# A change to a kernel

A Trainium2 kernel in Tile for eight cores. Each change is traced through the code before it is run; then its result is given, and at the end why.

## The inputs

From the reference program:

~~~python
kernel_name = 'mk_adaln_d1_jaxref_r4_f00bca'
~~~

The reference program's inputs, by name, type and shape, before any split over the cores:

~~~text
L0_attn_x: bfloat16 [4, 1024, 256]
L0_attn_rms_scale: bfloat16 [256]
L0_attn_split_scale: bfloat16 [256]
L0_attn_W_K: bfloat16 [256, 512]
L0_attn_W_ugg: bfloat16 [256, 1536]
L0_attn_W_out: bfloat16 [512, 256]
L0_ffn_Wg: bfloat16 [256, 8]
L0_ffn_bg: bfloat16 [8]
L0_ffn_W1: bfloat16 [8, 256, 1024]
L0_ffn_b1: bfloat16 [8, 1024]
L0_ffn_W2: bfloat16 [8, 1024, 256]
L0_ffn_b2: bfloat16 [8, 256]
L0_c: bfloat16 [4, 256]
L0_wmod: bfloat16 [256, 1536]
~~~

## The kernel

This version passes the check below.

~~~python
import concourse.bass as bass
import concourse.tile as tile
from concourse import mybir
from concourse.libnrt import (
    PhysicalAddress,
    get_dma_mask_from_physical,
    logical_to_physical_core_id,
)
from concourse.masks import make_identity, make_upper_triangular
AF = mybir.ActivationFunctionType
ALU = mybir.AluOpType
BF = mybir.dt.bfloat16
F32 = mybir.dt.float32
U32 = mybir.dt.uint32
ET = mybir.EngineType
P = 128
T = 4
D = 256
NE = 8
I32 = mybir.dt.int32
GROUPS = [(0, 2), (2, 1), (3, 1)]
CAPS = {3: 224, 4: 160, 5: 128, 6: 128, 7: 112}
LOADS = [0, 1, 3, 4, 5, 6, 7, 2]
def input_shard_spec():
    return {
        "L0_attn_x": (("core_a", "core_b"), "hbm", None),
        "L0_c": (("core_a", "core_b"), None),
    }
def _route(arm, src_rank, dst_rank):
    base = arm.logical - arm.logical % 8
    s = logical_to_physical_core_id(base + src_rank, arm.node_id_4)
    d = logical_to_physical_core_id(base + dst_rank, arm.node_id_4)
    pa = PhysicalAddress.from_phys(d)
    return pa.pnc, pa.rid, get_dma_mask_from_physical(s, d)
def kernel(tc: tile.TileContext, ins: dict, outs: list) -> None:
    nc = tc.nc
    out = outs[0]
    chip = [list(range(8))]
    with (
        tc.tile_pool(name="sb", bufs=1) as sb,
        tc.tile_pool(name="wk", bufs=3) as wk,
        tc.tile_pool(name="ps", bufs=8, space=bass.MemoryType.PSUM) as psp,
    ):
        def bank(shape, dt=F32):
            return psp.tile(shape, dt, name="bank", tag="bank")
        cins = [sb.tile([P, 1], F32, name=f"cin{j}") for j in range(4)]
        allr = sb.tile([P, 8, T, D], BF, name="allr")
        for j in range(4):
            nc.vector.memset(cins[j][:], 0.0)
        cT = sb.tile([P, 2], BF, name="cT")
        nc.sync.dma_start(out=cT[:], in_=ins["L0_c"][0, :].rearrange("(k p) -> p k", p=P))
        mhalf = sb.tile([P, 4], F32, name="mhalf")
        nc.vector.memset(mhalf[:], -0.5)
        junk0 = sb.tile([P, 1], F32, name="junk0")
        nc.scalar.activation(junk0[:], mhalf[:, 0:1], AF.Sigmoid)
        x = sb.tile([P, T, D], BF, name="x")
        xv = ins["L0_attn_x"][0].rearrange("(t p) d -> p t d", p=P)
        wmod = sb.tile([P, 2, 6 * D], BF, name="wmod")
        wmv = ins["L0_wmod"][:, :].rearrange("(k p) n -> p k n", p=P)
        nc.sync.dma_start(out=x[:, 0:2], in_=xv[:, 0:2])
        nc.scalar.dma_start(out=wmod[:, :, 0:512], in_=wmv[:, :, 0:512])
        nc.sync.dma_start(out=x[:, 2:4], in_=xv[:, 2:4])
        ident = sb.tile([P, P], BF, name="ident")
        make_identity(nc, ident[:])
        tri = sb.tile([P, P], BF, name="tri")
        make_upper_triangular(nc, tri[:], diag=False)
        iotaf = sb.tile([P, 512], F32, name="iotaf")
        nc.gpsimd.iota(iotaf[:], [[1, 512]], base=0, channel_multiplier=0, allow_small_or_imprecise_dtypes=True)
        pidx = sb.tile([P, 1], F32, name="pidx")
        nc.gpsimd.iota(pidx[:], [[0, 1]], base=0, channel_multiplier=1, allow_small_or_imprecise_dtypes=True)
        bgB = sb.tile([P, NE], BF, name="bgB")
        nc.scalar.dma_start(out=bgB[:], in_=ins["L0_ffn_bg"][:].unsqueeze(0).to_broadcast([P, NE]))
        stg = sb.tile([4, P], BF, name="stg")
        nc.scalar.dma_start(out=stg[0:2, :], in_=ins["L0_attn_rms_scale"][:].rearrange("(k p) -> k p", p=P))
        nc.scalar.dma_start(out=stg[2:4, :], in_=ins["L0_attn_split_scale"][:].rearrange("(k p) -> k p", p=P))
        atp = tc.tile_pool(name="at", bufs=1)
        at = atp.__enter__()
        wk_ = [at.tile([P, 2, 512], BF, name=f"watt{i}") for i in range(4)]
        uggv = ins["L0_attn_W_ugg"][:, :].rearrange("(k p) n -> p k n", p=P)
        nc.sync.dma_start(out=wk_[0][:], in_=ins["L0_attn_W_K"][:, :].rearrange("(k p) n -> p k n", p=P))
        nc.sync.dma_start(out=wk_[2][:], in_=uggv[:, :, 512:1024])
        nc.sync.dma_start(out=wk_[1][:], in_=uggv[:, :, 0:512])
        wmod2 = sb.tile([P, 2, 1024], BF, name="wmod2")
        nc.sync.dma_start(out=wmod2[:], in_=wmv[:, :, 512:1536])
        nc.sync.dma_start(out=wk_[3][:], in_=uggv[:, :, 1024:1536])
        wout = at.tile([P, 4, D], BF, name="wout")
        nc.sync.dma_start(out=wout[:], in_=ins["L0_attn_W_out"][:, :].rearrange("(k p) n -> p k n", p=P))
        wg = sb.tile([P, 2, NE], BF, name="wg")
        nc.sync.dma_start(out=wg[:], in_=ins["L0_ffn_Wg"][:, :].rearrange("(k p) n -> p k n", p=P))
        b2 = sb.tile([NE, D], BF, name="b2")
        nc.sync.dma_start(out=b2[:], in_=ins["L0_ffn_b2"][:, :])
        b1 = sb.tile([NE, 1024], BF, name="b1")
        nc.sync.dma_start(out=b1[:], in_=ins["L0_ffn_b1"][:, :])
        w1 = [sb.tile([P, 2, 1024], BF, name=f"w1_{e}") for e in range(NE)]
        w2 = [sb.tile([P, 8, D], BF, name=f"w2_{e}") for e in range(NE)]
        bgF = sb.tile([P, NE], F32, name="bgF")
        nc.vector.tensor_copy(bgF[:], bgB[:])
        bgv = sb.tile([P, NE], F32, name="bgv")
        ordi = sb.tile([P, NE], U32, name="ordi")
        nc.vector.max_with_indices(bgv[:], ordi[:], bgF[:])
        ordF = sb.tile([P, NE], F32, name="ordF")
        nc.vector.tensor_copy(ordF[:], ordi[:])
        w1v = ins["L0_ffn_W1"].rearrange("e (k p) f -> p e k f", p=P)
        w2v = ins["L0_ffn_W2"].rearrange("e (k p) f -> p e k f", p=P)
        eidx = {}
        def expert(q):
            if q not in eidx:
                eidx[q] = nc.values_load(ordi[0:1, q : q + 1], engines=[ET.SP], min_val=0, max_val=NE - 1)
            return eidx[q]
        def load_w1(q):
            return nc.sync.dma_start(out=w1[q][:], in_=w1v[:, bass.ds(expert(q), 1)].squeeze(1))
        def load_w2(q):
            return nc.sync.dma_start(out=w2[q][:], in_=w2v[:, bass.ds(expert(q), 1)].squeeze(1))
        for q in LOADS[:3]:
            load_w1(q)
            load_w2(q)
        def after(dma, on):
            info = mybir.DependencyInfo(mybir.DependencyClass.Sync, mybir.DependencyReason.DATA)
            tc.add_manual_dep(dma.ins, on.ins.name, info, reason="carry goes first")
        with tc.collective(replica_groups=chip, shared_outs=[c[:] for c in cins] + [allr[:]], sems=4 + len(GROUPS)) as cc:
            for arm in tc.SwitchCoreId([ET.Pool]):
                if arm.logical % 2 == 1:
                    _, _, m = _route(arm, arm.logical % 8 - 1, arm.logical % 8)
                    for j in range(4):
                        cc.wait_inc(cc.sems[j], bin(m).count("1"), acquire=[cins[j][:]])
            order = tc.manual_schedule(engines={ET.PE, ET.Activation, ET.DVE, ET.Pool})
            order.__enter__()
            phalf = sb.tile([P, 4], F32, name="phalf")
            nc.vector.memset(phalf[:], 0.5)
            ord8 = sb.tile([P, T, NE], F32, name="ord8")
            capB = sb.tile([P, NE], F32, name="capB")
            nc.vector.memset(capB[:], 512.0)
            for q, c in CAPS.items():
                nc.vector.memset(capB[:, q : q + 1], float(c))
            ones = sb.tile([P, P], BF, name="ones")
            nc.vector.memset(ones[:], 1.0)
            Kt = [at.tile([P, 513], F32, name=f"Kt{j}") for j in range(4)]
            for j in range(4):
                nc.vector.memset(Kt[j][:, 0:1], 1.0)
            wz = sb.tile([P, 512], BF, name="wz")
            nc.vector.memset(wz[:], 0.0)
            def warm(n):
                pw = bank([P, 512])
                for _ in range(n):
                    nc.tensor.matmul(pw[:], lhsT=wz[:, 0:P], rhs=wz[:], start=True, stop=True)
            warm(8)
            sg = sb.tile([P, 2], F32, name="sg")
            nc.scalar.activation(sg[:], cT[:], AF.Sigmoid)
            sc = sb.tile([P, 2], F32, name="sc")
            hi = sb.tile([P, 2, P], BF, name="hi")
            lo = sb.tile([P, 2, P], BF, name="lo")
            slo = sb.tile([P, 2], F32, name="slo")
            mvs = [wk.tile([P, 2, 2], F32, name=f"mv{hp}") for hp in range(2)]
            rss = [wk.tile([P, 2], F32, name=f"rs{hp}") for hp in range(2)]
            def stats_bn(srcs):
                sts = []
                for q in srcs:
                    st = wk.tile([P, 6], F32, name="st")
                    nc.vector.bn_stats(st[:], q)
                    sts.append(st)
                return sts
            def stats_rs(hp, sts):
                for i, st in enumerate(sts):
                    nc.vector.bn_aggr(mvs[hp][:, i], st[:])
                ve = wk.tile([P, 2], F32, name="ve")
                nc.vector.tensor_scalar_add(ve[:], mvs[hp][:, :, 1], 1e-5)
                nc.gpsimd.tensor_tensor(rss[hp][:], ve[:], mhalf[:, 0:2], op=ALU.pow)
            stats_rs(0, stats_bn([x[:, 0], x[:, 1]]))
            nc.vector.tensor_tensor(sc[:], cT[:], sg[:], op=ALU.mult)
            nc.vector.tensor_copy(hi[:], sc[:].unsqueeze(2).to_broadcast([P, 2, P]))
            nc.vector.tensor_tensor(slo[:], sc[:], hi[:, :, 0], op=ALU.subtract)
            nc.vector.tensor_copy(lo[:], slo[:].unsqueeze(2).to_broadcast([P, 2, P]))
            st1 = stats_bn([x[:, 2], x[:, 3]])
            m0 = bank([P, 512])
            for k in range(2):
                nc.tensor.matmul(m0[:], lhsT=hi[:, k], rhs=wmod[:, k, 0:512], start=k == 0, stop=k == 1)
            saB = sb.tile([P, D], BF, name="saB")
            caB = sb.tile([P, D], BF, name="caB")
            nc.scalar.activation(saB[:], m0[:, 0:D], AF.Copy)
            nc.scalar.activation(caB[:], m0[:, D : 2 * D], AF.Copy, bias=1.0)
            zz = at.tile([P, T, D], BF, name="zz")
            h = at.tile([P, T, D], BF, name="h")
            xnT = sb.tile([P, 2, 512], BF, name="xnT")
            ptx = [bank([P, 512], BF) for _ in range(2)]
            sss = [wk.tile([P, 2], F32, name=f"ss{hp}") for hp in range(2)]
            rns = [wk.tile([P, 2], F32, name=f"rn{hp}") for hp in range(2)]
            def zrow(hp):
                for i in range(2):
                    nc.vector.tensor_scalar(zz[:, 2 * hp + i], x[:, 2 * hp + i], mvs[hp][:, i, 0:1], rss[hp][:, i : i + 1], op0=ALU.subtract, op1=ALU.mult)
            def hrow(hp):
                s = slice(2 * hp, 2 * hp + 2)
                nc.vector.tensor_tensor(h[:, s], zz[:, s], caB[:].unsqueeze(1).to_broadcast([P, 2, D]), op=ALU.mult)
                nc.vector.tensor_tensor(h[:, s], h[:, s], saB[:].unsqueeze(1).to_broadcast([P, 2, D]), op=ALU.add)
                for i in range(2):
                    junk = wk.tile([P, D], BF, name="junk")
                    nc.scalar.activation(junk[:], h[:, 2 * hp + i], AF.Square, scale=1.0 / 16.0, accum_out=sss[hp][:, i : i + 1])
                nrm = wk.tile([P, 2], F32, name="nrm")
                nc.gpsimd.tensor_tensor(nrm[:], sss[hp][:], phalf[:, 0:2], op=ALU.pow)
                return nrm
            def xnrow(hp, nrm):
                ne = wk.tile([P, 2], F32, name="ne")
                nc.vector.tensor_scalar_add(ne[:], nrm[:], 1e-8)
                nc.vector.reciprocal(rns[hp][:], ne[:])
                for i in range(2):
                    t = 2 * hp + i
                    xn = wk.tile([P, D], BF, name="xn")
                    nc.vector.tensor_scalar_mul(xn[:], h[:, t], rns[hp][:, i : i + 1])
                    for k in range(2):
                        nc.tensor.transpose(ptx[k][:, t * P : (t + 1) * P], xn[:, k * P : (k + 1) * P], ident[:])
            gaB = sb.tile([P, D], BF, name="gaB")
            gbB = sb.tile([P, D], F32, name="gbB")
            mcol = sb.tile([P, 4], F32, name="mcol")
            def modrow2(col):
                m = bank([P, D])
                for k in range(2):
                    nc.tensor.matmul(m[:], lhsT=hi[:, k], rhs=wmod2[:, k, col : col + D], start=k == 0, stop=False)
                for k in range(2):
                    nc.tensor.matmul(m[:], lhsT=lo[:, k], rhs=wmod2[:, k, col : col + D], start=False, stop=k == 1)
                return m
            def clamp(dst, src):
                s1 = wk.tile([P, D], F32, name="s1")
                nc.vector.tensor_scalar(s1[:], src, 0.0, 0.5, op0=ALU.is_ge, op1=ALU.subtract)
                a1 = wk.tile([P, D], F32, name="a1")
                nc.scalar.activation(a1[:], src, AF.Abs, scale=2.0)
                nc.vector.scalar_tensor_tensor(dst, a1[:], 0.5, s1[:], op0=ALU.max, op1=ALU.mult)
            zrow(0)
            stats_rs(1, st1)
            nr0 = hrow(0)
            ptc = bank([P, 4], BF)
            nc.tensor.transpose(ptc[:], stg[:], ident[0:4, 0:4])
            warm(9)
            mga = modrow2(0)
            warm(5)
            zrow(1)
            nr1 = hrow(1)
            ccs = sb.tile([P, 4], F32, name="ccs")
            nc.vector.tensor_copy(ccs[:], ptc[:])
            ccol = sb.tile([P, 2], F32, name="ccol")
            nc.vector.tensor_tensor(ccol[:], ccs[:, 0:2], ccs[:, 2:4], op=ALU.mult)
            xnrow(0, nr0)
            clamp(gaB[:], mga[:])
            warm(4)
            xnrow(1, nr1)
            warm(2)
            nc.vector.tensor_scalar_mul(xnT[:, 0], ptx[0][:], ccol[:, 0:1])
            nc.scalar.activation(xnT[:, 1], ptx[1][:], AF.Copy, scale=ccol[:, 1:2])
            o = [at.tile([P, 512], BF, name=f"o{j}") for j in range(4)]
            ogs = [at.tile([P, 512], BF, name=f"og{j}") for j in range(4)]
            us = [at.tile([P, 512], BF, name=f"u{j}") for j in range(4)]
            gos = [at.tile([P, 512], BF, name=f"go{j}") for j in range(4)]
            carry = [sb.tile([P, 1], F32, name=f"carry{j}") for j in range(4)]
            def proj(i, j):
                m = bank([P, 512])
                for k in range(2):
                    nc.tensor.matmul(m[:], lhsT=wk_[i][:, k, j * P : (j + 1) * P], rhs=xnT[:, k], start=k == 0, stop=k == 1)
                return m
            def gates(j):
                pk = proj(0, j)
                nc.scalar.activation(Kt[j][:, 1:513], pk[:], AF.Sigmoid)
                omk = wk.tile([P, 512], BF, name="omk")
                nc.scalar.activation(omk[:], pk[:], AF.Sigmoid, scale=-1.0)
                pg = proj(2, j)
                sgi = wk.tile([P, 512], BF, name="sgi")
                nc.scalar.activation(sgi[:], pg[:], AF.Sigmoid)
                pu = proj(1, j)
                return omk, sgi, pu
            def uprod(j, omk, sgi, pu):
                g2 = wk.tile([P, 512], BF, name="g2")
                nc.vector.tensor_tensor(g2[:], omk[:], sgi[:], op=ALU.mult)
                nc.vector.tensor_tensor(us[j][:], pu[:], g2[:], op=ALU.mult)
            g_0 = gates(0)
            uprod(0, *g_0)
            hg = at.tile([P, T, D], BF, name="hg")
            woutg = at.tile([P, 4, D], BF, name="woutg")
            gaBB = gaB[:].unsqueeze(1).to_broadcast([P, 2, D])
            for q in range(2):
                s = slice(2 * q, 2 * q + 2)
                nc.gpsimd.tensor_tensor(woutg[:, s], wout[:, s], gaBB, op=ALU.mult)
            for q in range(2):
                s = slice(2 * q, 2 * q + 2)
                nc.gpsimd.tensor_tensor(hg[:, s], h[:, s], gaBB, op=ALU.mult)
            def scan(j):
                nc.vector.tensor_tensor_scan(o[j][:], Kt[j][:, 0:512], us[j][:], cins[j][:], op0=ALU.mult, op1=ALU.add)
                return nc.vector.tensor_tensor(carry[j][:], Kt[j][:, 512:513], o[j][:, 511:512], op=ALU.mult)
            def og(j):
                nc.vector.tensor_tensor(ogs[j][:], o[j][:], gos[j][:], op=ALU.mult)
            after(load_w1(LOADS[3]), scan(0))
            g_1 = gates(1)
            uprod(1, *g_1)
            after(load_w2(LOADS[3]), scan(1))
            g_2 = gates(2)
            uprod(2, *g_2)
            after(load_w1(LOADS[4]), scan(2))
            g_3 = gates(3)
            for j in range(4):
                po = proj(3, j)
                nc.scalar.activation(gos[j][:], po[:], AF.Sigmoid)
            og(0)
            uprod(3, *g_3)
            og(1)
            last = scan(3)
            after(load_w2(LOADS[4]), last)
            for e in LOADS[5:]:
                after(load_w1(e), last)
                after(load_w2(e), last)
            og(2)
            og(3)
            junk = wk.tile([P, 1], F32, name="junk1")
            nc.scalar.activation(junk[:], mhalf[:, 0:1], AF.Gelu_apprx_tanh)
            for arm in tc.SwitchCoreId([ET.Pool]):
                r = arm.logical % 8
                if r % 2 == 0:
                    pid, rid, m = _route(arm, r, r + 1)
                    for j in range(4):
                        cc.remote_dma(cins[j][:], carry[j][:], remote_sem=cc.sems[j], pid=pid, routing_id=rid, dma_engine_mask=m)
            nc.vector.tensor_copy(ord8[:], ordF[:].unsqueeze(1).to_broadcast([P, T, NE]))
            perm = sb.tile([NE, NE], BF, name="perm")
            nc.vector.tensor_scalar(perm[:], ordF[0:NE, :], pidx[0:NE, 0:1], None, op0=ALU.is_equal)
            iotab = sb.tile([P, 256], BF, name="iotab")
            nc.vector.tensor_copy(iotab[:], iotaf[:, 0:256])
            pb1 = bank([P, 8, NE])
            for f in range(8):
                nc.tensor.matmul(pb1[:, f], lhsT=b1[:, f * P : (f + 1) * P], rhs=perm[:], start=True, stop=True)
            cols = sb.tile([P, 8, NE], F32, name="cols")
            nc.scalar.activation(cols[:], pb1[:], AF.Copy)
            pb2 = bank([NE, D])
            nc.tensor.matmul(pb2[:], lhsT=perm[:], rhs=b2[:], start=True, stop=True)
            b2s = sb.tile([NE, D], BF, name="b2s")
            nc.scalar.activation(b2s[:], pb2[:], AF.Copy)
            pmc = bank([P, 4])
            for i in range(4):
                for k in range(2):
                    nc.tensor.matmul(pmc[:, i : i + 1], lhsT=wmod2[:, k, 256 + i * P : 256 + (i + 1) * P], rhs=hi[:, k, 0:1], start=k == 0, stop=k == 1)
            nc.scalar.activation(mcol[:, 0:2], pmc[:, 0:2], AF.Copy)
            nc.scalar.activation(mcol[:, 2:4], pmc[:, 2:4], AF.Copy, bias=1.0)
            h2T = sb.tile([P, 2, 512], BF, name="h2T")
            x2 = sb.tile([P, T, D], F32, name="x2")
            z2 = sb.tile([P, T, D], BF, name="z2")
            px = [bank([P, D]) for _ in range(T)]
            for t in range(T):
                nc.tensor.matmul(px[t][:], lhsT=ident[:], rhs=x[:, t], start=True, stop=False)
                nc.tensor.matmul(px[t][:], lhsT=ident[:], rhs=hg[:, t], start=False, stop=False)
            warm(2)
            for j in range(4):
                for t in range(T):
                    nc.tensor.matmul(px[t][:], lhsT=ogs[j][:, t * P : (t + 1) * P], rhs=woutg[:, j], start=False, stop=j == 3)
                if j < 2:
                    warm(2)
            warm(7)
            for hp in range(2):
                stats_rs(hp, stats_bn([px[2 * hp][:], px[2 * hp + 1][:]]))
            for hp in range(2):
                nmr = wk.tile([P, 1], F32, name="nmr")
                nc.vector.scalar_tensor_tensor(nmr[:], mvs[hp][:, 1, 0:1], -1.0, rss[hp][:, 1:2], op0=ALU.mult, op1=ALU.mult)
                nc.scalar.activation(z2[:, 2 * hp + 1], px[2 * hp + 1][:], AF.Identity, bias=nmr[:], scale=rss[hp][:, 1:2])
                nc.vector.tensor_scalar(z2[:, 2 * hp], px[2 * hp][:], mvs[hp][:, 0, 0:1], rss[hp][:, 0:1], op0=ALU.subtract, op1=ALU.mult)
                pth = [bank([P, 256], BF) for _ in range(2)]
                for i in range(2):
                    for k in range(2):
                        nc.tensor.transpose(pth[k][:, i * P : (i + 1) * P], z2[:, 2 * hp + i, k * P : (k + 1) * P], ident[:])
                s = slice(hp * 256, hp * 256 + 256)
                nc.scalar.activation(h2T[:, 0, s], pth[0][:], AF.Identity, bias=mcol[:, 0:1], scale=mcol[:, 2:3])
                nc.vector.tensor_scalar(h2T[:, 1, s], pth[1][:], mcol[:, 3:4], mcol[:, 1:2], op0=ALU.mult, op1=ALU.add)
            for t in range(T):
                nc.scalar.activation(x2[:, t], px[t][:], AF.Copy)
            mgb = modrow2(768)
            clamp(gbB[:], mgb[:])
            pl = bank([P, T, NE])
            for t in range(T):
                for k in range(2):
                    nc.tensor.matmul(pl[:, t], lhsT=h2T[:, k, t * P : (t + 1) * P], rhs=wg[:, k], start=k == 0, stop=k == 1)
            lg = sb.tile([P, T, NE], F32, name="lg")
            nc.vector.tensor_tensor(lg[:], pl[:], bgB[:].unsqueeze(1).to_broadcast([P, T, NE]), op=ALU.add)
            v8 = sb.tile([P, T, 8], F32, name="v8")
            i8 = sb.tile([P, T, 8], U32, name="i8")
            for t in range(T):
                nc.vector.max(v8[:, t], lg[:, t])
            for t in range(T):
                nc.vector.max_index(i8[:, t], v8[:, t], lg[:, t])
            f8 = sb.tile([P, T, 2], F32, name="f8")
            nc.vector.tensor_copy(f8[:], i8[:, :, 0:2])
            oh = sb.tile([P, T, NE], F32, name="oh")
            nc.vector.tensor_tensor(oh[:], ord8[:], f8[:, :, 0:1].to_broadcast([P, T, NE]), op=ALU.is_equal)
            oh2 = sb.tile([P, T, NE], F32, name="oh2")
            nc.vector.tensor_tensor(oh2[:], ord8[:], f8[:, :, 1:2].to_broadcast([P, T, NE]), op=ALU.is_equal)
            dl = sb.tile([P, T, 8], F32, name="dl")
            nc.vector.tensor_tensor(dl[:], v8[:], v8[:, :, 0:1].to_broadcast([P, T, 8]), op=ALU.subtract)
            th = sb.tile([P, T, 8], F32, name="th")
            nc.scalar.activation(th[:], dl[:], AF.Tanh, scale=0.5)
            M = sb.tile([P, T, NE], BF, name="M")
            nc.vector.tensor_tensor(M[:], oh[:], oh2[:], op=ALU.add)
            omt = sb.tile([P, T, 8], F32, name="omt")
            nc.vector.tensor_scalar(omt[:], th[:], -1.0, 1.0, op0=ALU.mult, op1=ALU.add)
            rom = sb.tile([P, T, 8], F32, name="rom")
            nc.vector.reciprocal(rom[:], omt[:])
            ex = sb.tile([P, T, 8], F32, name="ex")
            nc.vector.scalar_tensor_tensor(ex[:], th[:], 1.0, rom[:], op0=ALU.add, op1=ALU.mult)
            z = sb.tile([P, T, 1], F32, name="z")
            nc.vector.reduce_sum(z[:], ex[:], axis=mybir.AxisListType.X)
            s2 = sb.tile([P, T, 1], F32, name="s2")
            nc.vector.tensor_tensor(s2[:], ex[:, :, 0:1], ex[:, :, 1:2], op=ALU.add)
            dn = sb.tile([P, T, 1], F32, name="dn")
            nc.vector.scalar_tensor_tensor(dn[:], z[:], 1e-8, s2[:], op0=ALU.mult, op1=ALU.add)
            rd = sb.tile([P, T, 1], F32, name="rd")
            nc.vector.reciprocal(rd[:], dn[:])
            w12 = sb.tile([P, T, 2], F32, name="w12")
            nc.vector.tensor_tensor(w12[:], ex[:, :, 0:2], rd[:].to_broadcast([P, T, 2]), op=ALU.mult)
            nc.vector.tensor_tensor(oh[:], oh[:], w12[:, :, 0:1].to_broadcast([P, T, NE]), op=ALU.mult)
            nc.vector.tensor_tensor(oh2[:], oh2[:], w12[:, :, 1:2].to_broadcast([P, T, NE]), op=ALU.mult)
            cw = sb.tile([P, T, NE], F32, name="cw")
            nc.vector.tensor_tensor(cw[:], oh[:], oh2[:], op=ALU.add)
            atp.__exit__(None, None, None)
            hTp = tc.tile_pool(name="hT", bufs=3)
            hT_ = hTp.__enter__()
            acc = [hT_.tile([P, D], F32, name=f"acc{t}", bufs=1) for t in range(T)]
            def ffn1(q, src, c0, n):
                hT = hT_.tile([P, 8, 512], BF, name="hT")
                per = 512 // n
                for f0 in range(0, 8, per):
                    fs = range(f0, min(8, f0 + per))
                    pf = bank([P, per, n])
                    for f in fs:
                        for k in range(2):
                            nc.tensor.matmul(pf[:, f - f0], lhsT=w1[q][:, k, f * P : (f + 1) * P], rhs=src[:, k, c0 : c0 + n], start=k == 0, stop=k == 1)
                    for f in fs:
                        nc.scalar.activation(hT[:, f, 0:n], pf[:, f - f0], AF.Gelu_apprx_tanh, bias=cols[:, f, q : q + 1])
                return hT
            def ffn2(q, hT, c0, n):
                py = bank([n, D])
                for f in range(8):
                    nc.tensor.matmul(py[:], lhsT=hT[:, f, c0 : c0 + n], rhs=w2[q][:, f], start=f == 0, stop=f == 7)
                return py
            hT0 = ffn1(0, h2T, 0, 512)
            ppos = bank([P, T, NE])
            nc.tensor.matmul(ppos[:], lhsT=tri[:], rhs=M[:], start=True, stop=False)
            for d in range(1, T):
                nc.tensor.matmul(ppos[:, d:T], lhsT=ones[:], rhs=M[:, 0 : T - d], start=False, stop=d == T - 1)
            pcnt = bank([P, NE])
            for t in range(T):
                nc.tensor.matmul(pcnt[:], lhsT=ones[:], rhs=M[:, t], start=t == 0, stop=t == T - 1)
            pos = sb.tile([P, T, NE], F32, name="pos")
            nc.vector.scalar_tensor_tensor(pos[:], ppos[:], 1.0, M[:], op0=ALU.add, op1=ALU.mult)
            nc.vector.tensor_scalar_add(pos[:], pos[:], -1.0)
            over = sb.tile([P, NE], F32, name="over")
            nc.vector.tensor_tensor(over[:], pcnt[:], capB[:], op=ALU.is_gt)
            anyf = sb.tile([P, 1], F32, name="anyf")
            nc.vector.reduce_max(anyf[:], over[:], axis=mybir.AxisListType.X)
            anyi = sb.tile([P, 1], I32, name="anyi")
            nc.vector.tensor_copy(anyi[:], anyf[:])
            cwo = sb.tile([P, T, NE], F32, name="cwo")
            nc.vector.tensor_tensor(cwo[:], pos[:], capB[:].unsqueeze(1).to_broadcast([P, T, NE]), op=ALU.is_ge)
            nc.vector.tensor_tensor(cwo[:], cwo[:], cw[:], op=ALU.mult)
            cwb = sb.tile([P, T, NE], BF, name="cwb")
            nc.vector.tensor_copy(cwb[:], cw[:])
            tokw = sb.tile([P, T, NE, 3], BF, name="tokw")
            for t in range(T):
                nc.gpsimd.memset(tokw[:, t, :, 1:2], float(t * P))
            nc.gpsimd.tensor_copy(tokw[:, :, :, 0], pidx[:].unsqueeze(1).to_broadcast([P, T, NE]))
            nc.gpsimd.tensor_copy(tokw[:, :, :, 2], cw[:])
            Ps = {}
            def onehot(q):
                pq = hT_.tile([P, T, 256], BF, name="pq")
                for t in range(T):
                    nc.vector.tensor_scalar(pq[:, t, 0 : CAPS[q]], iotab[:, 0 : CAPS[q]], pos[:, t, q : q + 1], None, op0=ALU.is_equal)
                Ps[q] = pq
            def blocks(q):
                return [(b, min(P, CAPS[q] - b)) for b in range(0, CAPS[q], P)]
            pts = {}
            def gather(q):
                n = CAPS[q]
                pg = bank([P, 2, 256])
                for k in range(2):
                    for t in range(T):
                        nc.tensor.matmul(pg[:, k, 0:n], lhsT=z2[:, t, k * P : (k + 1) * P], rhs=Ps[q][:, t, 0:n], start=t == 0, stop=t == T - 1)
                pk = bank([P, 2, 4])
                for i, (b, m) in enumerate(blocks(q)):
                    for t in range(T):
                        nc.tensor.matmul(pk[0:m, i, 0:3], lhsT=Ps[q][:, t, b : b + m], rhs=tokw[:, t, q], start=t == 0, stop=t == T - 1)
                xg = wk.tile([P, 2, 256], BF, name="xg")
                for k in range(2):
                    nc.vector.tensor_scalar(xg[:, k, 0:n], pg[:, k, 0:n], mcol[:, 2 + k : 3 + k], mcol[:, k : k + 1], op0=ALU.mult, op1=ALU.add)
                for i, (b, m) in enumerate(blocks(q)):
                    tkw = wk.tile([P, 2], F32, name="tkw")
                    nc.vector.tensor_copy(tkw[0:m], pk[0:m, i, 1:3])
                    nc.vector.tensor_tensor(tkw[0:m, 0:1], tkw[0:m, 0:1], pk[0:m, i, 0:1], op=ALU.add)
                    pt = hT_.tile([P, 512], BF, name="pt", tag="pt", bufs=7)
                    nc.vector.tensor_scalar(pt[0:m], iotaf[0:m], tkw[0:m, 0:1], tkw[0:m, 1:2], op0=ALU.is_equal, op1=ALU.mult)
                    pts[q, i] = pt
                return xg
            ys = {}
            def expert_out(q, hT):
                for i, (b, m) in enumerate(blocks(q)):
                    py = ffn2(q, hT, b, m)
                    yb = hT_.tile([P, D], BF, name="yb", tag="yb", bufs=6)
                    nc.vector.tensor_copy(yb[0:m], py[:])
                    ys[q, i] = yb
            def combine(q, last):
                nb = blocks(q)
                for i, (b, m) in enumerate(nb):
                    for t in range(T):
                        nc.tensor.matmul(pacc[t // 2][:, t % 2], lhsT=pts[q, i][0:m, t * P : (t + 1) * P], rhs=ys[q, i][0:m], start=False, stop=last and i == len(nb) - 1 and t % 2 == 1)
            onehot(3)
            hT1 = ffn1(1, h2T, 0, 512)
            xg = {3: gather(3)}
            onehot(4)
            for t in range(T):
                py = ffn2(0, hT0, t * P, P)
                nc.vector.tensor_scalar_mul(acc[t][:], py[:], cw[:, t, 0:1])
            pcw = bank([NE, T, P], BF)
            for t in range(T):
                nc.tensor.transpose(pcw[:, t], cwb[:, t], ident[:])
            cwT = sb.tile([NE, T, P], BF, name="cwT")
            nc.vector.tensor_copy(cwT[:], pcw[:])
            hTq = {3: ffn1(3, xg[3], 0, CAPS[3])}
            pacc = [bank([P, 2, D]) for _ in range(2)]
            for i in range(2):
                nc.tensor.matmul(pacc[i][:], lhsT=wz[:, 0:P], rhs=wz[:], start=True, stop=False)
                for u in range(2):
                    nc.tensor.matmul(pacc[i][:, u], lhsT=cwT[:, 2 * i + u], rhs=b2s[:], start=False, stop=False)
            xg[4] = gather(4)
            onehot(5)
            for t in range(T):
                py = ffn2(1, hT1, t * P, P)
                nc.vector.scalar_tensor_tensor(acc[t][:], py[:], cw[:, t, 1:2], acc[t][:], op0=ALU.mult, op1=ALU.add)
            for q in range(4, 8):
                hTq[q] = ffn1(q, xg[q], 0, CAPS[q])
                expert_out(q - 1, hTq[q - 1])
                if q < 7:
                    xg[q + 1] = gather(q + 1)
                if q + 2 < 8:
                    onehot(q + 2)
                if q > 4:
                    combine(q - 2, False)
            res = [hT_.tile([P, n, D], BF, name=f"res{g}", bufs=1) for g, (_, n) in enumerate(GROUPS)]
            hd = ffn1(2, h2T, 0, 256)
            combine(6, False)
            expert_out(7, hTq[7])
            hd2 = ffn1(2, h2T, 256, 128)
            combine(7, True)
            base = [hT_.tile([P, D], F32, name=f"base{t}", bufs=1) for t in range(T)]
            for t in range(T):
                nc.vector.tensor_tensor(base[t][:], pacc[t // 2][:, t % 2], acc[t][:], op=ALU.add)
                nc.vector.tensor_tensor(base[t][:], base[t][:], gbB[:], op=ALU.mult)
                nc.vector.tensor_tensor(base[t][:], base[t][:], x2[:, t], op=ALU.add)
            def finish(g, hT):
                t0, n = GROUPS[g]
                for i in range(n):
                    t = t0 + i
                    py = ffn2(2, hT, i * P, P)
                    fo = wk.tile([P, D], F32, name="fo")
                    nc.vector.scalar_tensor_tensor(fo[:], py[:], cw[:, t, 2:3], gbB[:], op0=ALU.mult, op1=ALU.mult)
                    nc.vector.tensor_tensor(res[g][:, i], fo[:], base[t][:], op=ALU.add)
                for arm in tc.SwitchCoreId([ET.Pool]):
                    r = arm.logical % 8
                    if r == 0:
                        tot = sum(bin(_route(arm, q, 0)[2]).count("1") for q in range(1, 8))
                        cc.wait_inc(cc.sems[4 + g], tot, acquire=[allr[:, :, t0 : t0 + n]])
                    else:
                        pid, rid, m = _route(arm, r, 0)
                        cc.remote_dma(allr[:, r, t0 : t0 + n], res[g][:], remote_sem=cc.sems[4 + g], pid=pid, routing_id=rid, dma_engine_mask=m)
                for arm in tc.SwitchCoreId([ET.SP]):
                    if arm.logical % 8 == 0:
                        ov = out[:, :, :].rearrange("b (h t p) d -> p (b h) t d", h=2, p=P)
                        nc.sync.dma_start(out=ov[:, 0, t0 : t0 + n], in_=res[g][:])
                        for t in range(t0, t0 + n):
                            nc.sync.dma_start(out=ov[:, 1:8, t], in_=allr[:, 1:8, t])
            finish(0, hd)
            hd3 = ffn1(2, h2T, 384, 128)
            finish(1, hd2)
            finish(2, hd3)
            hTp.__exit__(None, None, None)
            order.__exit__(None, None, None)
~~~

## The check

Each version is built for the chip and then run in the instruction-level simulator with its race detector on. The run must end, and the outputs must be finite and agree with the reference within bounds. A version can fail by a data race, a semaphore race, a deadlock, NaN or inf, wrong values, a read of memory that it has not written, or a refusal by the build. The simulator fills memory that was never written with NaN and refuses most reads of bytes that still belong to an earlier tile. Tile gives a tile its slot at its first write; tiles of one tag take their slots in the order in which the code first writes them, while other ready work may be reordered; a deadlock over slots is found when the kernel is built. The race detector takes semaphore waits and drains, with what follows from them, as order. Queue order serves between TensorE's matmuls and transposes, except in the row-tile case below; on another engine it does not order a compute instruction's write after an earlier compute instruction's read, whatever the distance. It also counts as data races, when nothing orders them, two engines on one PSUM bank and 32-partition quadrant, reads included; two matmuls from different row tiles of one tiling mode into one bank and quadrant; and two Pool instructions in which different Q7 cores both read or both write the same 16 partitions, the cores being counted from each operand's start partition. A wait on an engine's compute instruction covers its earlier compute instructions. Most reads of SBUF or PSUM bytes last written under another tensor's name are refused, padding included.

## Change 1, to the kernel above

~~~diff
--- before.py
+++ after.py
@@ -522,6 +522,14 @@
             for t in range(T):
                 py = ffn2(1, hT1, t * P, P)
                 nc.vector.scalar_tensor_tensor(acc[t][:], py[:], cw[:, t, 1:2], acc[t][:], op0=ALU.mult, op1=ALU.add)
+            rv = nc.values_load(anyi[0:1, 0:1], engines=[ET.PE, ET.Activation, ET.DVE], min_val=0, max_val=1)
+            with tc.If(rv > 0):
+                for q in CAPS:
+                    for t0 in (0, 2):
+                        hT = ffn1(q, h2T, t0 * P, 256)
+                        for t in range(t0, t0 + 2):
+                            py = ffn2(q, hT, (t - t0) * P, P)
+                            nc.vector.scalar_tensor_tensor(acc[t][:], py[:], cwo[:, t, q : q + 1], acc[t][:], op0=ALU.mult, op1=ALU.add)
             for q in range(4, 8):
                 hTq[q] = ffn1(q, xg[q], 0, CAPS[q])
                 expert_out(q - 1, hTq[q - 1])
~~~

### Trace

1. There is one hunk. It adds `rv = nc.values_load(anyi[0:1, 0:1], ...)` on PE, Activation and DVE, then `tc.If(rv > 0)` around 10 passes (q = 3..7, t0 = 0 and 2). Each pass calls `ffn1(q, h2T, t0 * P, 256)`, two `ffn2` calls and two DVE accumulations into `acc[t]` with `cwo`. Tags touched are `hT` (bufs=3) and `bank` (bufs=8). No new named tile, semaphore or DMA appears.

2. Is `anyi` written before it is loaded? `nc.vector.tensor_copy(anyi[:], anyf[:])` writes all 128 partitions, from `reduce_max` over `over`. It is int32, and `over` comes from `is_gt`, so it holds 0 or 1, inside `min_val=0, max_val=1`. Tile tracks this read after write and emits its waits.

3. Could the engines take different branches? `pcnt` is `ones` against `M` summed over four t, so every partition holds the same count. All three engines load the same element, partition 0, and nothing later rewrites it. They agree on one core; cores may differ, but the block holds no cross-core instruction.

4. Which engines run inside? `ffn1` issues PE matmuls and ACT Gelu; `ffn2` issues PE matmuls; the accumulation is on DVE. That is exactly the load's engine list. No Pool instruction is inside, so the PSUM operands are legal.

5. Do the `hT` slots suffice? First writes so far are hT0, hT1 and `hTq[3]`, which fill three slots. hT0's last reader is the `ffn2(0, ...)` loop and hT1's is the `ffn2(1, ...)` loop, both before the block. `hTq[3]` stays live until `expert_out(3, ...)` after the block. Passes 1 and 2 can take the two freed slots. Pass 3 would lock up if slots went in strict rotation, since the third slot's reader lies after the If.

6. That rotation is not how slots are given: Tile allocates from a pool of free slots at first write. Pass 3 takes the slot of pass 1, whose two `ffn2` reads come earlier in the code. Passes 4 to 10 alternate the same way. After the block `hTq[4]` takes a free slot, and `expert_out(3, ...)` then releases the third. No cycle forms.

7. Do the PSUM banks suffice? Held across the block are the two `pacc` banks. The `px` banks were read out by the `x2` copies, `gather(4)`'s banks by its DVE operations, and expert 1's banks by the accumulation. Six are left. For n = 256, `per = 2`, so `ffn1` uses four banks of [128, 2, 256] fp32, exactly 2048 bytes each; `ffn2` uses [128, 256], 1 KiB, one at a time. Each is released by its ACT or DVE reader inside the block.

8. Does the open `pacc` group suffer? The Trainium skill states that a starting matmul clears written-bits over its own 2 KiB bank and quadrants. The new starts land in other banks, because two live tiles never share one. The two column halves of a `pf` bank run as successive groups, each closed before the next starts, on disjoint columns.

9. Are the operands ready and in bounds? `src[:, k, c0 : c0 + n]` gives 0:256 and 256:512 of `h2T`, all written. `(t - t0) * P` is 0 or 128, inside the 256 columns written in `hT`. `w1[q]` and `w2[q]` for 3..7 are loaded by SP, for 4..7 behind scans long before; no load waits on the If. `cols[:, f, q]` and `cwo[:, t, q]` are written earlier.

10. Are the values right when taken? `pos` is −1 for non-members, so `is_ge` against `capB` selects only members past the capacity, which `onehot` omits; multiplied by `cw`, each adds its missing output once. When not taken, `acc` keeps the passing result. `capB` for 0..2 is 512, which positions below 512 never reach.

11. Does a skipped block leave waits unmet? Later users of `acc`, the banks and the `hT` slots depend on instructions inside. Tile owns all semaphores and its If is a scheduled unit, so both paths are its responsibility; no hand-written wait counts an instruction inside. `acc` updates are DVE after DVE, with Tile's dependencies.

12. SBUF does not grow: the block reuses `hT` slots. The riskiest new access is the third pass's `hT` write while `hTq[3]` is live, and free-pool allocation with the earlier `ffn2` reads closes it. The remaining doubt is the branch's interaction with the manual schedule. The forecast is a pass.

Verdict before the run: it passes the check (chance of passing: 84 in 100).

### Result

The version deadlocked.

~~~text
concourse.bass_interp.DeadlockException: Deadlock detected!
Tile bank_3136 (needed by I-3134, BassTileConditionalBlock from kernel.py::526) is waiting for a slot of tag 'bank' (without tag= or offset=, a tile's tag is its name) of pool 'ps' (bufs=8); only 2 of that tag's slots are held (by bank_3038, bank_3039), but this control-flow block can't start until as many are free as its body uses.
If the tiles on a line above must be live at the same time, raise bufs= for their tag or give some of them another tag.
Core 0, ins I-3627, InstMatmult from kernel.py::424 deadlocked waiting for instruction I-3616, InstMatmult from kernel.py::431 to start in instruction I-3627
Core 0, ins I-3627, InstMatmult from kernel.py::424 deadlocked waiting for instruction I-3134, BassTileConditionalBlock from kernel.py::526 to start in instruction I-3627
Core 0, ins I-3628, InstMatmult from kernel.py::424 deadlocked waiting for instruction I-3616, InstMatmult from kernel.py::431 to start in instruction I-3628
Core 0, ins I-3628, InstMatmult from kernel.py::424 deadlocked waiting for instruction I-3627, InstMatmult from kernel.py::424 to start in instruction I-3628
Core 0, ins I-3629, InstMatmult from kernel.py::424 deadlocked waiting for instruction I-3628, InstMatmult from kernel.py::424 to start in instruction I-3629
Core 0, ins I-3631, InstMatmult from kernel.py::424 deadlocked waiting for instruction I-3630, InstMatmult from /op
~~~

## Trying a fix

The message says that I-3134, the conditional block, cannot start until as many `bank` slots are free as its body uses; bank_3038 and bank_3039 hold two of 8. These are likely the two `pacc` tiles, opened before the If and closed only by `combine(7, True)` after it. The body cycles four `ffn1` banks and two `ffn2` banks over ten passes, so it likely claims all 8, not the six that step 7 counted. I-3627, an `ffn1` matmul, waits for I-3134. The last line is cut. The added `with tc.If(rv > 0):` sets this off. The same slip threatens `hT`: `hTq[3]` holds one of three across it. A repair needs a point with both tags free: before `hTq[3]` and `pacc`, with expert 1's `ffn2` loop moved ahead so `hT1` is finished.

~~~diff
--- before.py
+++ after.py
@@ -512,12 +512,4 @@
             cwT = sb.tile([NE, T, P], BF, name="cwT")
             nc.vector.tensor_copy(cwT[:], pcw[:])
-            hTq = {3: ffn1(3, xg[3], 0, CAPS[3])}
-            pacc = [bank([P, 2, D]) for _ in range(2)]
-            for i in range(2):
-                nc.tensor.matmul(pacc[i][:], lhsT=wz[:, 0:P], rhs=wz[:], start=True, stop=False)
-                for u in range(2):
-                    nc.tensor.matmul(pacc[i][:, u], lhsT=cwT[:, 2 * i + u], rhs=b2s[:], start=False, stop=False)
-            xg[4] = gather(4)
-            onehot(5)
             for t in range(T):
                 py = ffn2(1, hT1, t * P, P)
@@ -531,4 +523,12 @@
                             py = ffn2(q, hT, (t - t0) * P, P)
                             nc.vector.scalar_tensor_tensor(acc[t][:], py[:], cwo[:, t, q : q + 1], acc[t][:], op0=ALU.mult, op1=ALU.add)
+            hTq = {3: ffn1(3, xg[3], 0, CAPS[3])}
+            pacc = [bank([P, 2, D]) for _ in range(2)]
+            for i in range(2):
+                nc.tensor.matmul(pacc[i][:], lhsT=wz[:, 0:P], rhs=wz[:], start=True, stop=False)
+                for u in range(2):
+                    nc.tensor.matmul(pacc[i][:, u], lhsT=cwT[:, 2 * i + u], rhs=b2s[:], start=False, stop=False)
+            xg[4] = gather(4)
+            onehot(5)
             for q in range(4, 8):
                 hTq[q] = ffn1(q, xg[q], 0, CAPS[q])
~~~

At the new place every earlier `bank` tile has its last reader behind it, and `hT0` and `hT1` are consumed, so 8 banks and three `hT` slots can be free. `acc` is initialised by expert 0, and `cwo` and `anyi` are written. No tile is added, so SBUF does not grow. `xg[3]` and the `pq` tile of `onehot(4)` live across the block, but the body uses neither tag. The remaining risk is a fault in the branch that the deadlock hid. Chance of passing: 88 in 100.

The patched version passed the check.

The run confirms that the build and the check accept the block before `hTq[3]` and `pacc`; the patched version was not run on a chip. The two runs put the body's demand for `bank` above six and at most 8, but do not show which it is, nor that `hT` alone would block. They also do not show whether the check's inputs take the branch. "not the six that step 7 counted" misreads: step 7's six are free banks, not used ones. The patch cures the fault for the check and keeps the whole change, giving up expert 1's `ffn2` loop behind expert 3's `ffn1` and `gather(4)`. "A repair needs a point with both tags free" is too strong; a smaller demand in the body could also do.

## Why change 1 failed

The rule is in the message: everything inside `tc.If(rv > 0)` is scheduled as one unit, and, as the message puts it, the block can't start until as many `bank` slots are free as its body uses. Releases inside the body did not bring that demand down to the free slots. One pass would fit in six, so the body is evidently charged for more than a pass. Before the change there was no such block: every `bank` tile was allocated in straight-line code, where each could take a slot as an earlier one was released.

On a chip. The build stops while the instructions are being ordered, so no program exists and nothing reaches a chip.

The trace in hindsight. Step 7 went wrong. It counted the free banks correctly ("Six are left") but compared them with one pass: "Each is released by its ACT or DVE reader inside the block." That assumed that recycling keeps the demand at entry down to what one pass needs. The `for q in CAPS` and `for t0 in (0, 2)` loops unroll to ten passes of six tiles, 60 bank tiles, which was never added up. The patched body has the same 60 tiles and passes with 8 slots, so slots are reused inside the block; the reuse just does not let it start with only six free.

Step 6 made the same assumption for `hT` ("Passes 4 to 10 alternate the same way"). Its ten tiles may call for all three of the tag's slots at entry, while `hTq[3]` holds one, so the entry rule leaves its "No cycle forms" unsupported, although no separate run shows that tag failing. Step 12 then rested the pass on this recycling. Step 11 mentioned that Tile's If is a scheduled unit, but used it only for semaphores and not for slots. Combining that with the unrolled counts and the live `pacc` and `hTq[3]` would have exposed the risk.

To carry over. When a change puts tile allocations inside a `tc.If`, count the tiles of each tag over the whole unrolled body and find the slots free at entry, which exclude those held by tiles that stay live past the block. If the count is larger than the free slots, do not count on releases inside the body to let the block start while such a tile is held. A count above `bufs` is not itself a fault: here 60 tiles passed once no `bank` tile had to stay live across the block.
